# A change to a kernel

A Trainium2 kernel in raw Bass. Each change is traced through the code before it is run; then its result is given, and at the end why.

## The inputs

From the reference program:

~~~python
kernel_name = 'mk_flamingo_gated_d1_seqx_r8_4a3878'
~~~

The reference program's inputs, by name, type and shape:

~~~text
x: float32 [16, 128, 128]
ctx_1024: float32 [16, 128, 128]
g_xattn: float32 [1]
g_ffn: float32 [1]
L0_xattn_Wq: float32 [128, 128]
L0_xattn_bq: float32 [128]
L0_xattn_Wk: float32 [128, 128]
L0_xattn_bk: float32 [128]
L0_xattn_Wv: float32 [128, 128]
L0_xattn_bv: float32 [128]
L0_xattn_Wo: float32 [128, 128]
L0_xattn_bo: float32 [128]
L0_ffn_gate_w: float32 [128, 8]
L0_ffn_gate_b: float32 [8]
L0_ffn_w1: float32 [8, 128, 512]
L0_ffn_b1: float32 [8, 512]
L0_ffn_w2: float32 [8, 512, 128]
L0_ffn_b2: float32 [8, 128]
~~~

## The kernel

This version passes the check below. Parts that the changes do not touch are left out, as marked.

~~~python
import numpy as np
import concourse.bass as bass
from concourse import mybir
from contextlib import ExitStack
SEQS, QLEN, D = 16, 128, 128
HEADS, HD = 16, 8
EXPERTS, HID = 8, 512
TOKENS = SEQS * QLEN
P = 128
CHUNK = 4
CT = CHUNK * QLEN
CHUNKS = SEQS // CHUNK
PAIRS = HEADS // 2
TERMS = 6
SLOTS = 8
HALVES = 2
ROWS = 64
RING = 2
NPART = 3
VW = HD + 1
VZ = 2 * VW
HC = HID // P
CAP = TOKENS + P
TILES = TOKENS // P + EXPERTS - 1
XW = D + EXPERTS
RW = 144
SCALE_AT, SHIFT_AT, TOKEN_AT = XW, XW + 1, XW + 2
# ... lines 28 to 33 stand in the diff
LATE = TILES - EARLY
FIRST_PACK = (("wk", D), ("bk", 1), ("wq", D), ("bq", 1), ("ident", P), ("bv", 1))
VALUE_PACK = (("wv", D),)
LATE_PACK = (("wo", D), ("wog", EXPERTS), ("gate_w", EXPERTS), ("centre", P), ("wo_rows", D), ("bo_col", 1),
             ("expert_no", EXPERTS), ("region", EXPERTS), ("upto", EXPERTS * EXPERTS), ("tiles_no", TILES),
             ("token_no", SEQS), ("row_no", 1), ("spare", RW))
HALF_PACK = (("identb", P), ("before", P))
ROW_PACK = (("bo", D), ("bog", EXPERTS), ("gate_b", EXPERTS), ("gates", 2))
TERM_PARTS = {"q": (0, 1, 2, 0, 1, 0), "k": (0, 0, 0, 1, 1, 2)}
def build(nc, io):
    fp32, bf16 = mybir.dt.float32, mybir.dt.bfloat16
    i32, u32 = mybir.dt.int32, mybir.dt.uint32
    ALU, ACT, AX = mybir.AluOpType, mybir.ActivationFunctionType, mybir.AxisListType
    ds = bass.ds
    rows_dram = nc.dram_tensor("rows_dram", [EXPERTS * CAP + P, RW], fp32, kind="Internal").ap()
    with ExitStack() as ctx:
        def sb(name, shape, dt=fp32):
            return ctx.enter_context(nc.sbuf_tensor(name, shape, dt))
        def sem(name):
            return ctx.enter_context(nc.semaphore(name))
        packs = {n: sb(f"{n}_pack", [P, sum(w for _, w in fields)], dt)
                 for n, fields, dt in (("first", FIRST_PACK, fp32), ("value", VALUE_PACK, fp32), ("late", LATE_PACK, fp32),
                                       ("half", HALF_PACK, bf16), ("row", ROW_PACK, fp32))}
        def field(pack, fields, name, width=None):
            at = 0
# ... lines 59 to 68 left out
        identb, before = (field("half", HALF_PACK, n) for n, _ in HALF_PACK)
# ... lines 70 to 95 left out
        probs = [sb(f"probs{u}", [P, HALVES, 2, CHUNK, P]) for u in range(2)]
        oT = [sb(f"oT{u}", [P, HALVES, P]) for u in range(2)]
# ... lines 98 to 101 left out
        logit, top, shifted, escore, hit = (sb(n, E3) for n in ("logit", "top", "shifted", "escore", "hit"))
        found = sb("found", E3, u32)
        best2 = sb("best2", [P, SEQS, 2])
        chosenb = [sb(f"chosenb{g}", [P, GROUP + 1, EXPERTS], bf16) for g in range(GROUPS)]
        apart, lead, pickno, esum, erec, w_a, w_b, weight, place = (
            sb(n, [P, SEQS]) for n in ("apart", "lead", "pickno", "esum", "erec", "w_a", "w_b", "weight", "place"))
# ... lines 108 to 114 left out
        bases, limit, limit_step = sb("bases", [P, GROUPS, EXPERTS]), sb("limit", [P, EXPERTS + 1]), sb("limit_step", [P, EXPERTS])
# ... lines 116 to 134 left out
        pairs = [ctx.enter_context(nc.psum_tensor(f"pair{i}", [P, 2 * CT], fp32)) for i in range(3)]
        act_bank, dve_bank = (ctx.enter_context(nc.psum_tensor(f"bank{i}", [P, CT], fp32)) for i in (6, 7))
        bank = [pair[:, k * CT:(k + 1) * CT] for pair in pairs for k in range(2)]
        bank += [act_bank[:, :], dve_bank[:, :]]
        pv_out = act_bank[:, 0:HALVES * P].rearrange("p (t q) -> p t q", t=HALVES)
        heads_turned = act_bank[:, 256:384]
        max_turned = act_bank[0:4 * PAIRS, 384:384 + P // 2].bitcast(bf16)
        pv_turned = dve_bank[:, 0:HALVES * P]
        projected = dve_bank[:, 256:256 + XW]
        gate_x = dve_bank[:, 392:392 + CHUNK * EXPERTS]
        ranks = dve_bank[:, 424:424 + (GROUP + 1) * EXPERTS].rearrange("p (t e) -> p t e", e=EXPERTS)
# ... lines 146 to 166 left out
        s_s2, s_exp, s_pv, s_ot, s_ott = (sem(n) for n in (
            "shifted_halves_ready", "probs_halves_ready", "pv_done", "pv_evacuated", "pv_transposed"))
        s_rs, s_norm, s_ht, s_htc, s_wo, s_x1 = (sem(n) for n in (
            "sums_inverted", "heads_normalised", "heads_transposed", "headsT_ready", "output_projected", "x1_ready"))
        s_st2, s_ag2, s_veps2, s_rstd2 = (sem(n) for n in ("x1_stats_ready", "x1_moments_ready", "x1_veps_ready", "x1_rstd_ready"))
        s_shift, s_gexp, s_oh, s_rank, s_routed = (sem(n) for n in (
            "gate_logits_shifted", "gate_exp_ready", "choice_ready", "ranks_ready", "row_places_ready"))
        s_scat, s_scat_last = sem("first_rows_scattered"), sem("last_rows_scattered")
        s_base = sem("next_group_bases_ready")
# ... lines 176 to 184 left out
        class Order:
            def __init__(self, eng, s):
                self.eng, self.sem, self.n, self.at = eng, s, 0, {}
            def after(self, ins):
                self.mark(ins, None)
                self.eng.wait_ge(self.sem, self.n)
            def mark(self, ins, what):
                self.n += 1
                ins.then_inc(self.sem, 1)
                self.at[what] = self.n
# ... lines 195 to 208 left out
        FRONT_K, FRONT_Q, FRONT_G = {2: 2, 6: 3}, {3: 2, 7: 3}, {4: 2, 8: 3}
        ROUTE, PLACE = {9: 0, 13: 1}, {11: 0}
        def items(n):
            return [n - lag if 0 <= n - lag < SEQS else None for lag in (0, LAG_MT, LAG_S2, LAG_PV, LAG_HT)]
        def pair_uses():
            for n in range(SEQS):
                q, _, s, _, _ = items(n)
                for t in range(HALVES):
                    if s is not None:
                        yield "shifted", s, t
                    if q is not None:
                        yield "score", q, t
                if n in FRONT_K:
                    yield "k", FRONT_K[n], 0
                if n in FRONT_Q:
                    yield "q", FRONT_Q[n], 0
        uses = list(pair_uses())
        home = {use: k % 3 for k, use in enumerate(uses)}
        ahead = {use: uses[k - 3] if k >= 3 else ("start", k, 0) for k, use in enumerate(uses)}
        for k, s in enumerate(range(SEQS - LAG_S2, SEQS)):
            for t, last in enumerate((("score", SEQS - 1, 0), ("shifted", SEQS - LAG_S2 - 1, 1))):
                home["shifted", s, t] = home[last]
                ahead["shifted", s, t] = ("shifted", s - 1, t) if k else last
        spare_pair = home["score", SEQS - 1, 1]
# ... lines 233 to 238 stand in the diff
                return bank[{"k": (0, 3), "q": (2, 5)}[n][c]]
            return bank[2 * home[n, c, 0]]
        def turned_bank(c):
            return bank[(1, 4)[c]] if c < 2 else bank[2 * home["k", c, 0] + 1]
        def value_bank(c):
            return bank[6] if c < 2 else bank[2 * home["q", c, 0] + 1]
        def group(g):
            return slice(g * GROUP, (g + 1) * GROUP)
        def out_place(t):
            if t < EARLY - 1:
                return bank[6][:, t * D:(t + 1) * D]
            return bank[5 + (t - EARLY + 1) % 2][:, 0:D]
        block = ctx.enter_context(nc.Block())
        @block.sync
        def _(sp):
            def load_x(c):
                sp.dma_start(x[:, chunk(c), 0:D], io["x"][:, chunk(c), :]).then_inc(s_xin[c], 16)
            def load_ctx(c):
                sp.dma_start(ctxT[:, c * CT:(c + 1) * CT], io["ctxT"][:, c * CT:(c + 1) * CT]).then_inc(s_cin[c], 16)
            def slots(c):
                zeros = io["zeros"].to_broadcast([2 * HD, PAIRS * CT])
                for n, slot, source in (("k", 6, io["minus"]), ("k", 7, zeros), ("q", 6, zeros), ("q", 7, zeros)):
                    sp.dma_start(stack[n][slot:P:SLOTS, c].rearrange("r g t -> r (g t)"), source).then_inc(s_slots[c], 16)
            def fill(n, c, k):
# ... lines 263 to 311 left out
            sp.wait_ge(s_scat, 16 * (SEQS - GROUP))
# ... lines 313 to 316 left out
            sp.wait_ge(s_scat_last, 16 * GROUP)
# ... lines 318 to 321 left out
        def _(pool):
# ... lines 323 to 358 left out
            def powers2(g):
                pool.wait_ge(s_veps2, g + 1)
                G.tensor_tensor(rstd2[:, group(g)], veps2[:, group(g)], power[:, group(g)], ALU.pow).then_inc(s_rstd2, 1)
            def scatter(seqs):
                for t in seqs:
                    pool.wait_ge(s_routed, t // GROUP + 1)
                    pool.indirect_dma_start(rows_dram, bass.IndirectOffsetOnAxis(ap=rowpos[:, t:t + 1], axis=0),
                                            routed[:, t, :], None).then_inc(s_scat if t < SEQS - GROUP else s_scat_last, 16)
            def split_max(n):
                pool.wait_ge(s_mx, HALVES * (n + 1))
# ... lines 369 to 434 left out
        def _(act):
# ... lines 436 to 485 left out
            def exponent(s, t):
                if t == 0:
                    wait(act, s_pv, s - 1)
                act.wait_ge(s_s2, HALVES * s + t + 1)
                A(probs[s % 2][:, t].rearrange("p h g q -> p (h g q)"), pairs[home["shifted", s, t]][:, :], ACT.Exp,
                  scale=HD ** -0.5).then_inc(s_exp, 1)
            def gate_exp(g):
                act.wait_ge(s_shift, g + 1)
                A(escore[:, group(g), :], shifted[:, group(g), :], ACT.Exp).then_inc(s_gexp, 1)
# ... lines 495 to 505 left out
            for n in range(SEQS):
# ... lines 507 to 522 left out
                    c, u = seq_of(m)
                    act.wait_ge(s_mtc, m + 1)
                    act.dma_start(qst[6:P:32, c, :, u], nmaxT[m % 2][:, :]).then_inc(s_mrow[m % 4], 16)
                if n - 1 in ROUTE:
                    gate_exp(ROUTE[n - 1])
                if s is not None:
                    exponent(s, 1)
                if n in FRONT_K:
                    high("k", FRONT_K[n])
                    turn_out(FRONT_K[n])
                if n in FRONT_Q:
                    high("q", FRONT_Q[n])
                    values(FRONT_Q[n])
            exponent(13, 0)
            act.wait_ge(s_ht, 12)
            act.wait_ge(s_mt, 16)
            copy_max(15, late_max)
            copy_heads(11, late_heads)
            exponent(13, 1)
            act.wait_ge(s_pv, 13)
            copy_sums(12)
            exponent(14, 0)
            act.wait_ge(s_pv, 14)
            copy_sums(13)
            act.wait_ge(s_ht, 13)
# ... lines 548 to 559 stand in the diff
            copy_heads(14, late_heads)
            act.wait_ge(s_ht, 16)
            copy_heads(15, late_heads)
            def copy_w1(t):
                e = act.value_load(tab[0:1, t:t + 1], min_val=0, max_val=EXPERTS - 1)
                A(w1cur[t % R], wexp[:, ds(e, 1), HC * D:WROW].rearrange("p a w -> p (a w)"), ACT.Copy).then_inc(s_w1, 1)
            def scale_rows(t):
                act.wait_ge(s_tile[t % LOADS], 16 * (t // LOADS + 1))
                wait(act, s_tt, t - R + 1)
                A(scaled[t % R], rows[t][:, 0:D], ACT.Identity, bias=rows[t][:, SHIFT_AT:SHIFT_AT + 1],
                  scale=rows[t][:, SCALE_AT:SCALE_AT + 1]).then_inc(s_z, 1)
            def turn_rows(t):
                act.wait_ge(s_tt, t + 1)
                wait(act, s_up, t - R + 1)
                A(rowsT[t % R], bank[0][:, 0:P], ACT.Copy).then_inc(s_ttc, 1)
            def relu(t):
                act.wait_ge(s_up, t + 1)
                wait(act, s_down, t - R + 1)
                for c in range(HC if t < EARLY else HC - 1):
                    ins = A(hidT[t % R][:, c, :], bank[1 + t % 2][:, c * P:(c + 1) * P], ACT.Relu,
                            bias=w1cur[t % R][:, HID + c:HID + c + 1])
                ins.then_inc(s_ra, 1)
            act.wait_ge(s_taba, 1)
# ... lines 583 to 590 stand in the diff
                    scale_rows(t + 1)
                if t < TILES:
                    turn_rows(t)
                if t > 0:
                    relu(t - 1)
                if t + 1 == EARLY:
                    scale_rows(t + 1)
        @block.vector
        def _(dve):
            order = Order(dve, s_chain)
            V = nc.vector
            V.memset(onesb[:, :], 1.0).then_inc(s_ones, 1)
            V.memset(qst[:, 0].rearrange("p g t -> p (g t)").bitcast(fp32), 0.0).then_inc(s_clear["q"], 1)
            for g in range(GROUPS):
                V.memset(chosenb[g][:, GROUP, :], 0.0)
            V.memset(done[:, EXPERTS:EXPERTS + 1], 0.0)
            V.memset(again[:, 0:EARLY], 0)
            V.memset(limit[:, EXPERTS:EXPERTS + 1], float(EXPERTS * CAP + P))
            V.memset(routed[:, :, SCALE_AT:RW], 0.0)
            def first_stats(c):
                dve.wait_ge(s_xin[c], 16)
                for b in range(c * CHUNK, (c + 1) * CHUNK):
                    ins = V.bn_stats(stats[:, b, :], x[:, b, 0:D])
                order.after(ins)
# ... lines 615 to 638 left out
            V.tensor_copy(gwc[:, :], bank[7][:, 0:EXPERTS]).then_inc(s_gwc, 1)
# ... lines 640 to 647 left out
            def first_gates():
                dve.wait_ge(s_gox, 1)
                V.tensor_copy(wog, bank[7][:, 8:16])
                dve.wait_ge(s_row, 16)
                V.tensor_copy(bog, bank[7][:, 16:24]).then_inc(s_wog, 1)
                dve.wait_ge(s_shift1, 2)
                x_gate(0, bank[7][:, 64:96])
                x_gate(1, bank[7][:, 96:128])
                dve.wait_ge(s_gates, 1)
            turned = pv_turned.rearrange("p (j w) -> p j w", w=32)[:, :, 0:VZ].rearrange("p j (r d) -> p j r d", r=2)
            def maxima(q, t):
                if t == 0:
                    wait(dve, s_nm, q - 1)
                dve.wait_ge(s_s1, HALVES * q + t + 1)
                V.reduce_max(smax[q % 2][:, :, CHUNK * t:CHUNK * (t + 1)],
                             pairs[home["score", q, t]][:, :].rearrange("p (h g k) -> p h g k", h=2, g=CHUNK), axis=AX.X)\
# ... lines 664 to 670 left out
            def second_veps(g):
                dve.wait_ge(s_ag2, GROUP * (g + 1))
                V.tensor_scalar(veps2[:, group(g)], mv2[:, group(g), 1], EPS, None, ALU.add).then_inc(s_veps2, 1)
            GE = [P, GROUP, EXPERTS]
# ... lines 675 to 678 left out
            def scale_logits(g):
                dve.wait_ge(s_rstd2, g + 1)
                of = group(g)
                order.mark(V.tensor_tensor(logit[:, of, :], routed[:, of, D:XW], wide(rstd2[:, of]), ALU.mult), "logit")
            def bias_logits(g):
                of = group(g)
                order.need("logit")
                order.mark(V.tensor_tensor(logit[:, of, :], logit[:, of, :], all_rows(gate_b), ALU.add), "logit")
            def sort_logits(g):
                order.need("logit")
                for t in range(g * GROUP, (g + 1) * GROUP):
                    ins = V.max(top[:, t, :], logit[:, t, :])
                order.mark(ins, "top")
            def shift_logits(g):
                of = group(g)
                order.need("top")
                V.tensor_tensor(shifted[:, of, :], top[:, of, :], top[:, of, 0:1].to_broadcast(GE), ALU.subtract)\
                 .then_inc(s_shift, 1)
            def find_experts(g):
                order.need("top")
                for t in range(g * GROUP, (g + 1) * GROUP):
                    ins = V.max_index(found[:, t, :], top[:, t, :], logit[:, t, :])
                order.mark(ins, "found")
            def take_best(g):
                of = group(g)
                order.need("found")
                order.mark(V.tensor_copy(best2[:, of, :], found[:, of, 0:2]), "best")
            def how_far_apart(g):
                of = group(g)
                order.need("best")
# ... lines 709 to 717 stand in the diff
                order.need("lead")
                order.mark(V.scalar_tensor_tensor(out=pickno[:, of], in0=lead[:, of], scalar=0.0, in1=best2[:, of, 0],
                                                  op0=ALU.max, op1=ALU.add), "pick")
            def mark_choice(g):
                order.need("pick")
                V.tensor_tensor(chosenb[g][:, 0:GROUP, :], all_rows(expert_no), wide(pickno[:, group(g)]), ALU.is_equal)\
# ... lines 724 to 729 stand in the diff
                order.mark(V.scalar_tensor_tensor(out=w_b[:, of], in0=lead[:, of], scalar=0.0, in1=escore[:, of, 0],
                                                  op0=ALU.is_le, op1=ALU.mult), "sums")
            def invert_sums(g):
                of = group(g)
                order.need("sums")
                V.reciprocal(erec[:, of], esum[:, of])
                order.mark(V.tensor_tensor(weight[:, of], w_a[:, of], w_b[:, of], ALU.add), "weight")
            def weigh_rows(g):
                of = group(g)
                order.need("weight")
                order.mark(V.tensor_tensor(weight[:, of], weight[:, of], erec[:, of], ALU.mult), "weight")
            def scale_rows(g):
                of = group(g)
                order.need("weight")
                order.mark(V.tensor_tensor(routed[:, of, SCALE_AT], weight[:, of], rstd2[:, of], ALU.mult), "scale")
            def shift_rows(g):
                of = group(g)
                order.need("scale")
                V.scalar_tensor_tensor(out=routed[:, of, SHIFT_AT], in0=mv2[:, of, 0], scalar=-1.0, in1=routed[:, of, SCALE_AT],
                                       op0=ALU.mult, op1=ALU.mult)
            def choose(g):
                scale_logits(g)
                bias_logits(g)
                sort_logits(g)
                shift_logits(g)
                find_experts(g)
                take_best(g)
                how_far_apart(g)
            def weigh(g):
                take_lead(g)
                pick_later(g)
                mark_choice(g)
                sum_scores(g)
                invert_sums(g)
                weigh_rows(g)
                scale_rows(g)
# ... lines 766 to 772 stand in the diff
            def keep_chosen(g):
                of = group(g)
                order.need("hit")
                order.mark(V.tensor_tensor(hit[:, of, :], hit[:, of, :], chosenb[g][:, 0:GROUP, :], ALU.mult), "hit")
            def sum_places(g):
                of = group(g)
                order.need("hit")
                order.mark(V.reduce_sum(place[:, of], hit[:, of, :], axis=AX.X), "place")
            def round_places(g):
# ... lines 782 to 792 stand in the diff
                order.after(V.tensor_tensor(tab8[:, :, :], upto, of_each.unsqueeze(1).to_broadcast(E88), ALU.mult))
                order.after(V.reduce_sum(ends[:, :], tab8[:, :, :], axis=AX.X))
                order.after(V.tensor_tensor(past[:, 0:tiles, :], ends[:, :].unsqueeze(1).to_broadcast(shape),
                                            tiles_no[:, 0:tiles].unsqueeze(2).to_broadcast(shape), ALU.is_le))
                order.after(V.reduce_sum(tile_e[:, 0:tiles], past[:, 0:tiles, :], axis=AX.X))
                if tiles == LATE:
                    V.tensor_tensor(past_limit[:, :, :], past[:, :, :], limit_step[:, :].unsqueeze(1).to_broadcast(shape), ALU.mult)
                order.after(V.tensor_tensor(past[:, 0:tiles, :], past[:, 0:tiles, :],
                                            adjust[:, :].unsqueeze(1).to_broadcast(shape), ALU.mult))
                order.after(V.reduce_sum(tile_r[:, 0:tiles], past[:, 0:tiles, :], axis=AX.X))
            def early_counts():
                dve.wait_ge(s_base, GROUPS - 1)
                order.after(V.tensor_tensor(count_i[:, :], base(GROUPS - 1), region, ALU.subtract))
                order.after(V.tensor_scalar(count_i[:, :], count_i[:, :], 7, None, ALU.arith_shift_right))
                order.after(V.tensor_copy(full[:, :], count_i[:, :]))
                order.after(V.tensor_scalar(adjust[:, :], full[:, :], -float(P), float(CAP), ALU.mult, ALU.add))
            def early_table():
                past_ends(EARLY, full[:, :])
                V.tensor_scalar(tab[:, 0:EARLY], tile_e[0:1, 0:EARLY], float(EXPERTS - 1), None, ALU.min)
                order.after(V.tensor_scalar(tile_at[:, 0:EARLY], tiles_no[:, 0:EARLY], float(P), float(P), ALU.mult, ALU.add))
                V.tensor_tensor(tab[:, TILES:TILES + EARLY], tile_at[0:1, 0:EARLY], tile_r[0:1, 0:EARLY], ALU.add).then_inc(s_taba, 1)
            def early_done():
                order.after(V.tensor_tensor(behind[:, :], full[:, :], ends[:, :], ALU.subtract))
                order.after(V.tensor_scalar(behind[:, :], behind[:, :], float(EARLY), 0.0, ALU.add, ALU.max))
                order.after(V.tensor_tensor(done[:, 0:EXPERTS], behind[:, :], full[:, :], ALU.min))
                order.after(V.tensor_tensor(behind[:, :], done[:, 1:EXPERTS + 1], done[:, 0:EXPERTS], ALU.subtract))
                V.tensor_scalar(first_at[:, :], done[:, 0:1], float(P), float(P), ALU.mult, ALU.add)
            def late_table():
                dve.wait_ge(s_base, GROUPS)
# ... lines 822 to 838 left out
            def weighted_heads(v):
# ... lines 840 to 842 left out
                V.tensor_tensor(heads_out[:, :, :, :], turned[:, :, :, 0:HD],
                                rsum[:, :, :].unsqueeze(3).to_broadcast([P, PAIRS, 2, HD]), ALU.mult).then_inc(s_norm, 1)
# ... lines 845 to 848 left out
            for n in range(SEQS):
# ... lines 850 to 862 left out
                if g3 is not None:
                    keep_chosen(g3)
                    scale_rows(g3)
# ... lines 866 to 869 left out
                if g3 is not None:
                    sum_places(g3)
                    shift_rows(g3)
# ... lines 873 to 879 left out
                if g2 is not None:
                    sum_scores(g2)
                if g3 is not None:
                    round_places(g3)
# ... lines 884 to 889 left out
                if g2 is not None:
                    invert_sums(g2)
# ... lines 892 to 903 left out
                if n in PLACE:
                    dve.wait_ge(s_rank, PLACE[n] + 1)
# ... lines 906 to 915 left out
                if g2 is not None:
                    add_bases(g2)
                    weigh_rows(g2)
# ... lines 919 to 922 left out
            weigh_rows(1)
            moments(10)
            gather_moments(10)
            dve.wait_ge(s_rank, 2)
            add_bases(1)
            scale_rows(1)
            dve.wait_ge(s_wo, 12)
            add_x(11, late_projected)
            keep_chosen(1)
            shift_rows(1)
            moments(11)
            sum_places(1)
            gather_moments(11)
            round_places(1)
            second_veps(2)
            dve.wait_ge(s_ott, 13)
            weighted_heads(12)
            dve.wait_ge(s_ott, 14)
            weighted_heads(13)
            scale_logits(2)
            dve.wait_ge(s_wo, 13)
            add_x(12, late_projected)
            bias_logits(2)
            moments(12)
            sort_logits(2)
            gather_moments(12)
            shift_logits(2)
            find_experts(2)
            take_best(2)
            how_far_apart(2)
# ... lines 953 to 992 stand in the diff
            def copy_w1(t, e):
                wait(dve, s_up, t - R + 1)
                wait(dve, s_ra, t - R + 1)
                V.tensor_copy(w1cur[t % R], wexp[:, ds(e, 1), HC * D:WROW].rearrange("p a w -> p (a w)")).then_inc(s_w1, 1)
            def add_b2(t, e):
                dve.wait_ge(s_tile[t % LOADS], 16 * (t // LOADS + 1))
                V.tensor_tensor(result[t], rows[t][:, 0:D], b2g[:, ds(e, 1), :].rearrange("p a d -> p (a d)"), ALU.add)\
                 .then_inc(s_xb2, 1)
            def relu(t):
                dve.wait_ge(s_up, t + 1)
                dve.wait_ge(s_w1, t + 1)
                c = HC - 1
                V.tensor_scalar(hidT[t % R][:, c, :], bank[3 + t % 2][:, 0:P], w1cur[t % R][:, HID + c:HID + c + 1], 0.0,
                                ALU.add, ALU.max).then_inc(s_rv, 1)
            def add_out(t):
                dve.wait_ge(s_down, max(t + 1, EARLY - 1))
                dve.wait_ge(s_xb2, t + 1)
                V.scalar_tensor_tensor(out=result[t], in0=out_place(t), scalar=gates[:, 1:2], in1=result[t],
                                       op0=ALU.mult, op1=ALU.add).then_inc(s_res, 1)
            dve.wait_ge(s_tabb, 1)
            dve.wait_ge(s_b2g, 1)
            dve.wait_ge(s_w1, EARLY)
            AHEAD = 2
            for t in range(EARLY, EARLY + AHEAD):
# ... lines 1017 to 1031 left out
        def _(pe):
# ... lines 1033 to 1052 left out
            def keep_warm(times, where=bank[5]):
                for k in range(times):
                    M(where, onesb[:, :], onesb[:, 0:1].to_broadcast([P, CT]), start=True, stop=True)
            pe.wait_ge(s_ones, 1)
            keep_warm(WARM)
            pe.wait_ge(s_first, 16)
            project_k(0)
            keep_warm(6)
# ... lines 1061 to 1063 left out
            keep_warm(3)
            project_q(0)
            pe.wait_ge(s_late, 16)
            M(bank[7][:, 0:EXPERTS], centre, gate_w, start=True, stop=True).then_inc(s_gwp, 1)
# ... lines 1068 to 1071 left out
            M(bank[7][:, 8:16], wo_rows, gwc[:, :], start=True, stop=True)
            M(bank[7][:, 16:24], bo_col.to_broadcast([P, P]), gwc[:, :], start=True, stop=True)
            gate_of_x(0, bank[7][:, 64:96])
            pe.wait_ge(s_xn["pool"], 1)
            turn_x(1)
            keep_warm(3)
# ... lines 1078 to 1080 left out
            def pair_free(use):
                kind, k, t = ahead[use]
                if kind == "score":
                    pe.wait_ge(s_mx, HALVES * k + t + 1)
                elif kind == "shifted":
                    pe.wait_ge(s_exp, HALVES * k + t + 1)
# ... lines 1087 to 1098 left out
                else:
                    pe.wait_ge(s_rest["q"], 2)
                    pe.wait_ge(s_xtc, 2)
            def scores(q, t):
                c, u = seq_of(q)
                if q % CHUNK == 0 and t == 0:
                    for n in "kq":
                        pe.wait_ge(s_stack[n][c], ALL_STACK)
                    pe.wait_ge(s_slots[c], 64 if c else 16)
                pair_free(("score", q, t))
                out = pairs[home["score", q, t]]
                for g in range(CHUNK * t, CHUNK * (t + 1)):
                    for hp in range(2):
                        at = CT * hp + P * (g % CHUNK)
                        ins = M(out[:, at:at + P], qst[rows64(hp), c, g, u], kst[rows64(hp), c, g, u], start=True, stop=True)
                ins.then_inc(s_s1, 1)
            def shifted_scores(s, t):
                c, u = seq_of(s)
                if t == 0:
                    pe.wait_ge(s_mrow[s % 4], 16 * (s // 4 + 1))
                pair_free(("shifted", s, t))
                out = pairs[home["shifted", s, t]]
                for g in range(CHUNK * t, CHUNK * (t + 1)):
                    for hp in range(2):
# ... lines 1123 to 1129 stand in the diff
                    ins = M(ranks[:, b + 1:, :], onesb[:, :], chosenb[g][:, b:b + 1, :].to_broadcast([P, GROUP - b, EXPERTS]),
                            start=False, stop=b == GROUP - 1)
                ins.then_inc(s_rank, 1)
            def weigh_values(v, pv_out=pv_out):
                pe.wait_ge(s_exp, HALVES * (v + 1))
                pe.wait_ge(s_vc, v // CHUNK + 1)
                for half in range(HALVES):
                    for r in range(2):
                        for j in range(CHUNK):
                            ins = M(pv_out[32 * j:32 * j + VZ, half, :], vall[:, v, CHUNK * half + j, VZ * r:VZ * (r + 1)],
                                    probs[v % 2][:, half, r, j, :], start=r == 0, stop=r == 1)
                ins.then_inc(s_pv, 1)
            def turn_max(m, out=max_turned):
                pe.wait_ge(s_nm, m + 1)
                T(out, nmax[m % 2][:, :, :, :].rearrange("p h s g -> p (h s g)"), identb).then_inc(s_mt, 1)
            def turn_heads(h, out=heads_turned):
                pe.wait_ge(s_norm, h + 1)
                T(out, heads_out[:, :, :, :].rearrange("p j r d -> p (j r d)"), ident).then_inc(s_ht, 1)
            def turn_sums(v):
                pe.wait_ge(s_ot, v + 1)
                for half in range(HALVES):
                    ins = T(pv_turned[:, half * P:(half + 1) * P], oT[v % 2][:, half, :], ident)
                ins.then_inc(s_ott, 1)
            def project_out(h, out=projected):
                pe.wait_ge(s_htc, h + 1)
                M(out, headsT[:, :], wox, start=True, stop=True).then_inc(s_wo, 1)
            for n in range(SEQS):
# ... lines 1157 to 1175 left out
                if n == 0:
                    pe.wait_ge(s_vc, 1)
                    project_v(1)
                    gate_of_x(1, bank[7][:, 96:128]).then_inc(s_gox, 1)
# ... lines 1180 to 1191 left out
                if v is not None or h is not None or n in FRONT_G or n in PLACE:
                    pe.wait_ge(s_vc, 2)
                    wait(pe, s_norm, n - LAG_PV)
                    wait(pe, s_x1, n - LAG_HT)
                    wait(pe, s_xg, len([k for k in FRONT_G if k < n]) + 2)
                    wait(pe, s_base, len([k for k in PLACE if k < n]))
# ... lines 1198 to 1203 left out
                if n in PLACE:
                    rank(PLACE[n])
            shifted_scores(13, 0)
            shifted_scores(13, 1)
            pe.wait_ge(s_mx, HALVES * SEQS)
            turn_max(15, late_max)
            turn_heads(11, late_heads)
            pe.wait_ge(s_ot, 12)
            pe.wait_ge(s_mtc, 15)
            pe.wait_ge(s_htc, 11)
            weigh_values(12)
            pe.wait_ge(s_norm, 12)
            pe.wait_ge(s_x1, 11)
            rank(1)
            project_out(11, late_projected)
            shifted_scores(14, 0)
            shifted_scores(14, 1)
            pe.wait_ge(s_base, 2)
            turn_sums(12)
            weigh_values(13)
            pe.wait_ge(s_mtc, 16)
            turn_heads(12, late_heads)
            turn_sums(13)
            pe.wait_ge(s_x1, 12)
            project_out(12, late_projected)
            shifted_scores(15, 0)
            turn_heads(13, late_heads)
# ... lines 1231 to 1245 stand in the diff
            project_out(14, late_projected)
            pe.wait_ge(s_htc, 15)
            turn_heads(15, late_heads)
# ... lines 1249 to 1260 stand in the diff
                wait(pe, s_ttc, t)
                T(bank[0][:, 0:P], scaled[t % R], ident).then_inc(s_tt, 1)
            def up(t):
                pe.wait_ge(s_ttc, t + 1)
                pe.wait_ge(s_w1, t + 1)
                wait(pe, s_ra, t - 1)
                wait(pe, s_rv, t - 1 - EARLY)
                for c in range(HC):
                    out = bank[1 + t % 2][:, c * P:(c + 1) * P] if t < EARLY or c < HC - 1 else bank[3 + t % 2][:, 0:P]
                    ins = M(out, w1cur[t % R][:, c * P:(c + 1) * P], rowsT[t % R], start=True, stop=True)
                ins.then_inc(s_up, 1)
            def down(t):
                if t == EARLY:
                    pe.wait_ge(s_tabb, 1)
                e = pe.value_load(tab[0:1, t:t + 1], min_val=0, max_val=EXPERTS - 1)
                if t >= EARLY:
                    pe.wait_ge(s_res, t - 1)
                    pe.wait_ge(s_rv, t - EARLY + 1)
                pe.wait_ge(s_ra, t + 1)
                for c in range(HC):
                    ins = M(out_place(t), hidT[t % R][:, c, :], wexp[:, ds(e, 1), c * D:(c + 1) * D].rearrange("p a d -> p (a d)"),
                            start=c == 0, stop=c == HC - 1)
                ins.then_inc(s_down, 1)
            for t in range(TILES + 2):
                if t < TILES:
# ... lines 1286 to 1291 stand in the diff
           L0_xattn_Wo, L0_xattn_bo, L0_ffn_gate_w, L0_ffn_gate_b, L0_ffn_w1, L0_ffn_b1, L0_ffn_w2, L0_ffn_b2):
    import concourse.bacc as bacc
    from concourse.bass_utils import run_bass_kernel_spmd
    import ml_dtypes
    a = {k: np.asarray(v) for k, v in dict(
        x=x, ctx=ctx_1024, wq=L0_xattn_Wq, bq=L0_xattn_bq, wk=L0_xattn_Wk, bk=L0_xattn_bk, wv=L0_xattn_Wv,
        bv=L0_xattn_bv, wo=L0_xattn_Wo, bo=L0_xattn_bo, gw=L0_ffn_gate_w, gb=L0_ffn_gate_b, w1=L0_ffn_w1,
        b1=L0_ffn_b1, w2=L0_ffn_w2, b2=L0_ffn_b2, gx=g_xattn, gf=g_ffn).items()}
    def by_parity(w):
        return w.reshape(PAIRS, 2, HD, -1).transpose(1, 2, 0, 3).reshape(D, -1)
    f, e = np.float32, np.arange(EXPERTS)
    spare = np.zeros((P, RW), f)
    spare[:, TOKEN_AT] = np.full(P, TOKENS, np.int32).view(f)
    minus = np.zeros((2 * HD, PAIRS * CT), ml_dtypes.bfloat16)
    minus[0:2 * HD:4] = -1
    values = {
        "wq": by_parity(a["wq"]).T, "wk": by_parity(a["wk"]).T, "wv": a["wv"].T, "wo": a["wo"].T,
        "wog": np.zeros((D, EXPERTS), f), "wo_rows": a["wo"], "bo_col": a["bo"][:, None], "bog": np.zeros((1, EXPERTS), f),
        "centre": (np.eye(D) - np.full((D, D), 1 / D)).astype(f),
        "bq": by_parity(a["bq"]), "bk": by_parity(a["bk"]), "bv": a["bv"][:, None], "bo": a["bo"][None],
        "gates": np.concatenate([a["gx"], a["gf"]])[None], "gate_w": a["gw"], "gate_b": a["gb"][None],
        "ident": np.eye(P, dtype=f), "identb": np.eye(P, dtype=ml_dtypes.bfloat16),
        "before": np.triu(np.ones((P, P)), 1).astype(ml_dtypes.bfloat16),
        "expert_no": np.tile(e.astype(f), (P, 1)), "region": np.tile((e * CAP + P).astype(f), (P, 1)),
# ... lines 1316 to 1338 left out
~~~

## The check

Each version is built for the chip and then run in the instruction-level simulator with its race detector on. The run must end, and the outputs must be finite and agree with the reference within bounds. A version can fail by a data race, a semaphore race, a deadlock, NaN or inf, wrong values, a read of memory that it has not written, or a refusal by the build. The simulator fills memory that was never written with NaN and refuses most reads of bytes that still belong to an earlier tile. The race detector takes semaphore waits and drains, with what follows from them, as order. Queue order serves between TensorE's matmuls and transposes, except in the row-tile case below; on another engine it does not order a compute instruction's write after an earlier compute instruction's read, whatever the distance. It also counts as data races, when nothing orders them, two engines on one PSUM bank and 32-partition quadrant, reads included; two matmuls from different row tiles of one tiling mode into one bank and quadrant; and two Pool instructions in which different Q7 cores both read or both write the same 16 partitions, the cores being counted from each operand's start partition. A wait on an engine's compute instruction covers its earlier compute instructions. Most reads of SBUF or PSUM bytes last written under another tensor's name are refused, padding included.

## Change 1, to the kernel above

~~~diff
--- before.py
+++ after.py
@@ -28,6 +28,7 @@
 WROW = HID + HC * D + HC
 WARM = 10
 EPS = 1e-5
+EXP_LEAST = -87.33654475
 GROUP = CHUNK
 GROUPS = SEQS // GROUP
 EARLY = -(-((SEQS - GROUP) * QLEN - EXPERTS * (P - 1)) // P)
@@ -233,6 +234,7 @@
         assert sorted({home["shifted", SEQS - 1, 0], home["shifted", SEQS - 1, 1], spare_pair}) == [0, 1, 2]
         late_turned, late_projected = bank[2 * spare_pair], bank[2 * spare_pair + 1][:, 0:XW]
         late_sums = bank[2 * home["shifted", SEQS - 1, 0]][:, 0:HALVES * P].rearrange("p (t q) -> p t q", t=HALVES)
+        late_ranks = bank[2 * home["shifted", SEQS - 1, 0] + 1][:, 0:(GROUP + 1) * EXPERTS].rearrange("p (t e) -> p t e", e=EXPERTS)
         late_heads, late_max = late_turned[:, 0:P], late_turned[0:4 * PAIRS, P:P + P // 2].bitcast(bf16)
         def front_bank(n, c):
             if c < 2:
@@ -548,12 +550,12 @@
             copy_heads(12, late_heads)
             exponent(14, 1)
             exponent(15, 0)
+            gate_exp(2)
             exponent(15, 1)
             act.wait_ge(s_pv, 15)
             copy_sums(14)
             act.wait_ge(s_ht, 14)
             copy_heads(13, late_heads)
-            gate_exp(2)
             act.wait_ge(s_pv, 16)
             copy_sums(15, late_sums)
             act.wait_ge(s_ht, 15)
@@ -583,8 +585,7 @@
             act.wait_ge(s_wexp, 16 * EXPERTS)
             for t in range(EARLY):
                 copy_w1(t)
-                if t == 1:
-                    gate_exp(GROUPS - 1)
+            gate_exp(GROUPS - 1)
             scale_rows(0)
             for t in range(TILES + 1):
                 if t + 1 < TILES and t + 1 != EARLY:
@@ -709,9 +710,9 @@
                 order.mark(V.tensor_tensor(apart[:, of], best2[:, of, 1], best2[:, of, 0], ALU.subtract), "apart")
             def take_lead(g):
                 of = group(g)
-                dve.wait_ge(s_gexp, g + 1)
+                dve.wait_ge(s_shift, g + 1)
                 order.need("apart")
-                order.mark(V.scalar_tensor_tensor(out=lead[:, of], in0=escore[:, of, 1], scalar=0.0, in1=apart[:, of],
+                order.mark(V.scalar_tensor_tensor(out=lead[:, of], in0=shifted[:, of, 1], scalar=EXP_LEAST, in1=apart[:, of],
                                                   op0=ALU.is_gt, op1=ALU.mult), "lead")
             def pick_later(g):
                 of = group(g)
@@ -724,6 +725,7 @@
                  .then_inc(s_oh, 1)
             def sum_scores(g):
                 of = group(g)
+                dve.wait_ge(s_gexp, g + 1)
                 V.reduce_sum(esum[:, of], escore[:, of, :], axis=AX.X)
                 V.scalar_tensor_tensor(out=w_a[:, of], in0=lead[:, of], scalar=0.0, in1=escore[:, of, 1],
                                        op0=ALU.is_gt, op1=ALU.mult)
@@ -766,7 +768,7 @@
                 shift_rows(g)
             def base(g):
                 return region if g == 0 else bases[:, g, :] if g < GROUPS else limit[:, 0:EXPERTS]
-            def add_bases(g):
+            def add_bases(g, ranks=ranks):
                 of = group(g)
                 order.mark(V.tensor_tensor(hit[:, of, :], ranks[:, 0:GROUP, :], all_rows(base(g)), ALU.add), "hit")
                 V.tensor_tensor(base(g + 1), ranks[:, GROUP, :], base(g), ALU.add).then_inc(s_base, 1)
@@ -782,11 +784,6 @@
                 of = group(g)
                 order.need("place")
                 V.tensor_copy(rowpos[:, of], place[:, of]).then_inc(s_routed, 1)
-            def to_places(g):
-                add_bases(g)
-                keep_chosen(g)
-                sum_places(g)
-                round_places(g)
             E88 = [P, EXPERTS, EXPERTS]
             def past_ends(tiles, of_each):
                 shape = [P, tiles, EXPERTS]
@@ -953,40 +950,43 @@
             take_lead(2)
             pick_later(2)
             mark_choice(2)
+            sum_scores(2)
+            invert_sums(2)
+            weigh_rows(2)
+            dve.wait_ge(s_rank, 3)
+            add_bases(2, late_ranks)
+            scale_rows(2)
+            keep_chosen(2)
+            shift_rows(2)
+            sum_places(2)
+            round_places(2)
+            early_counts()
             dve.wait_ge(s_ott, 15)
-            dve.wait_ge(s_rank, 3)
             weighted_heads(14)
-            add_bases(2)
-            sum_scores(2)
-            keep_chosen(2)
-            invert_sums(2)
-            sum_places(2)
             dve.wait_ge(s_wo, 14)
             add_x(13, late_projected)
-            weigh_rows(2)
             moments(13)
-            scale_rows(2)
             gather_moments(13)
-            shift_rows(2)
-            round_places(2)
+            early_table()
             dve.wait_ge(s_ott, 16)
             weighted_heads(15)
             dve.wait_ge(s_wo, 15)
             add_x(14, late_projected)
             moments(14)
             gather_moments(14)
-            early_counts()
+            early_done()
             dve.wait_ge(s_wo, 16)
             add_x(15, late_projected)
             moments(SEQS - 1)
             gather_moments(SEQS - 1)
             second_veps(GROUPS - 1)
-            early_table()
             choose(GROUPS - 1)
-            early_done()
             weigh(GROUPS - 1)
             dve.wait_ge(s_rank, GROUPS)
-            to_places(GROUPS - 1)
+            add_bases(GROUPS - 1)
+            keep_chosen(GROUPS - 1)
+            sum_places(GROUPS - 1)
+            round_places(GROUPS - 1)
             late_table()
             def expert_of(t):
                 return dve.value_load(tab[0:1, t:t + 1], min_val=0, max_val=EXPERTS - 1)
@@ -1123,7 +1123,7 @@
                         at = CT * hp + P * (g % CHUNK)
                         ins = M(out[:, at:at + P], kst[rows64(hp), c, g, u], qst[rows64(hp), c, g, u], start=True, stop=True)
                 ins.then_inc(s_s2, 1)
-            def rank(g):
+            def rank(g, ranks=ranks):
                 pe.wait_ge(s_oh, g + 1)
                 M(ranks, before, chosenb[g][:, :, :], start=True, stop=False)
                 for b in range(GROUP):
@@ -1231,15 +1231,15 @@
             shifted_scores(15, 1)
             pe.wait_ge(s_ot, 14)
             weigh_values(14)
+            pe.wait_ge(s_exp, HALVES * SEQS - 1)
+            rank(2, late_ranks)
             weigh_values(15, late_sums)
             pe.wait_ge(s_norm, 14)
             turn_sums(14)
-            rank(2)
             pe.wait_ge(s_x1, 13)
             project_out(13, late_projected)
             pe.wait_ge(s_htc, 14)
             turn_heads(14, late_heads)
-            pe.wait_ge(s_base, 3)
             pe.wait_ge(s_norm, 15)
             turn_sums(15)
             pe.wait_ge(s_x1, 14)
@@ -1249,12 +1249,8 @@
             pe.wait_ge(s_x1, 15)
             project_out(15, late_projected)
             pe.wait_ge(s_ot, 16)
-            pe.wait_ge(s_veps2, GROUPS)
-            keep_warm(12, bank[2 * home["shifted", SEQS - 1, 0]])
             pe.wait_ge(s_x1, SEQS)
-            pe.wait_ge(s_routed, GROUPS - 1)
-            rank(GROUPS - 1)
-            keep_warm(5, bank[2 * home["shifted", SEQS - 1, 0]])
+            keep_warm(8, bank[2 * home["shifted", SEQS - 1, 0]])
             pe.wait_ge(s_wexp, 16 * EXPERTS)
             def turn_rows(t):
                 pe.wait_ge(s_z, t + 1)
@@ -1286,6 +1282,9 @@
                     turn_rows(t)
                 if 0 < t <= TILES:
                     up(t - 1)
+                if t == 1:
+                    pe.wait_ge(s_norm, SEQS)
+                    rank(GROUPS - 1)
                 if t >= 2:
                     down(t - 2)
 def kernel(x, ctx_1024, g_xattn, g_ffn, L0_xattn_Wq, L0_xattn_bq, L0_xattn_Wk, L0_xattn_bk, L0_xattn_Wv, L0_xattn_bv,
~~~

### Trace

1. Hunks in order.
- Constants: `EXP_LEAST` is added.
- Shared views: `late_ranks`, 40 fp32 columns of `bank[2 * home["shifted", 15, 0] + 1]`.
- ACT tail: `gate_exp(2)` moves to just after `exponent(15, 0)`.
- ACT tiles: `gate_exp(3)` moves after all `copy_w1` calls.
- DVE `take_lead`: waits on `s_shift` and reads `shifted`, not `escore`.
- DVE `sum_scores`: gains the `s_gexp` wait.
- `add_bases` and `rank` take a `ranks` parameter; `to_places` is inlined.
- DVE tail: group 2 routing and `early_counts` move before `weighted_heads(14)`; `early_table` and `early_done` move up.
- PE tail: `rank(2, late_ranks)` follows `weigh_values(14)` behind `s_exp`; the waits on `s_base` 3, `s_veps2` and `s_routed` go; `keep_warm` shrinks.
- PE loop: `rank(3)` moves to t == 1, behind `s_norm` 16.

2. Constants. GROUP = 4, GROUPS = 4. EARLY = ceil((1536 - 1016)/128) = 5, TILES = 23, LATE = 18. `late_ranks` is 5*8 = 40 columns, 160 bytes inside one 2 KiB bank, and splits into [P, 5, 8] as `ranks` does. It is part of the same pair tensor the scores use, so the owner name does not change. No new storage is allocated.

3. Is the bank of `late_ranks` free when PE writes it? It is the second half of the pair holding `shifted(15, 0)`. That pair's last reader is `exponent(15, 0)`, the increment numbered 2*15 + 1 = 31 of `s_exp`. PE has `pe.wait_ge(s_exp, HALVES * SEQS - 1)`, which is 31. `exponent(15, 1)` may still run, but it reads the pair of `("shifted", 12, 1)`; the assert says the three pairs differ. DVE maxima on it are finished: PE waited `s_mx` 32 earlier. The bank is free.

4. Who uses that bank afterwards? `weigh_values(15, late_sums)` and `keep_warm(8, ...)` write bank 2*home, the other half of the pair. `late_projected` and `late_heads` lie in the spare pair. DVE reads `late_ranks` in `add_bases(2, late_ranks)` behind `dve.wait_ge(s_rank, 3)`. The next PE write there can only come in the tile loop, after `pe.wait_ge(s_x1, SEQS)`; `add_x(15)` is issued after `add_bases(2)` on DVE, and a wait on an instruction covers earlier ones. No bank collision arises, which the Trainium skill's PSUM page counts per bank and 32-partition quadrant, reads included.

5. Accumulation bits: the first matmul of `rank` has `start=True` across all 40 columns, the next ones are `start=False` within them, and no other group is open in the bank. The skill's PSUM page has the first flagged matmul clear the whole bank's bits; no partial sum is lost, since the scores were consumed.

6. Removed `pe.wait_ge(s_base, 3)` before `turn_sums(15)`: it held bank 7 while DVE read `ranks` for group 2. Group 2 now lives elsewhere; group 1's read is covered by `pe.wait_ge(s_base, 2)`, still printed. `turn_sums(15)` keeps `s_norm` 15 for the read by `weighted_heads(14)`. Likewise the `s_routed` 3 wait protected nothing left in bank 7.

7. `rank(3)` writes bank 7 columns 424 to 463. Last DVE read there is `weighted_heads(15)`, which `pe.wait_ge(s_norm, SEQS)` covers; ACT does not read bank 7 in the printed tail. `add_bases(3)` waits `s_rank` 4. Loop writes go to banks 0 to 6 (`out_place` gives 5 or 6), so DVE's read meets no matmul. `mark_choice(3)` is waited through `s_oh` 4.

8. Does the moved group 2 chain deadlock? `rank(2)` needs `s_oh` 3 from `mark_choice(2)`. Before that DVE needs `s_ott` 14, `s_wo` 13 and `s_rstd2` 3: `turn_sums(13)` and `project_out(12)` precede `shifted_scores(15, 0)` on PE, and `powers2(2)` needs `second_veps(2)`, issued earlier. `take_lead(2)` waits only on DVE's own increments, `s_shift` 3 and the one marked "apart". `sum_scores(2)` waits `s_gexp` 3: ACT's `gate_exp(2)` follows `exponent(15, 0)`, which needs `s_s2` 31 and `s_pv` 14, both from PE before `rank(2)`. PE's `s_exp` 31 precedes `gate_exp(2)`, and `gate_exp(2)` needs `s_shift` 3, issued before `mark_choice(2)`. No circle.

9. After that DVE runs `early_counts`, whose `s_base` 3 comes from `add_bases(2)`. Its `s_ott` 15 needs PE `weigh_values(15)`, hence `s_exp` 32; `exponent(15, 1)` follows `gate_exp(2)` on ACT. `turn_sums(14)` needs `s_ot` 15, given after `s_pv` 15. `project_out(13)` needs `s_x1` 13 (`add_x(12)`, earlier) and `s_htc` 14 (`copy_heads(13)`). `turn_heads(14)` needs `s_norm` 15, and DVE reaches `weighted_heads(14)`. All advance.

10. Does group 3 circle through the tile loop? PE at t = 0 needs `s_z` 1 from ACT `scale_rows(0)`, which now sits behind `gate_exp(3)`. That needs `s_shift` 4 from `choose(3)`, which needs `s_wo` 16 and `s_rstd2` 4, both ahead of the loop. ACT also needs `s_taba` from `early_table`, now before `weighted_heads(15)`. At t = 1, `turn_rows(1)` and `up(0)` need ACT's `scale_rows(1)`, `turn_rows(0)` and five `copy_w1`. Row loads need `s_scat` 192, fed by group 2's `s_routed` 3. `rank(3)` then needs `s_oh` 4, and `mark_choice(3)` precedes the `s_gexp` 4 wait. The loads before `s_scat_last` are left out, but the printed waits place early ones after `s_scat`.

11. Same-engine hazards. Is `shifted` visible when DVE reads it back? The skill's VectorE page says the drain does not make a read-after-write safe; `dve.wait_ge(s_shift, g + 1)` does, for its own increment g + 1. `lead` in `sum_scores` is covered by `order.need("lead")` in `pick_later`. `weight`, `scale`, `hit`, `place` keep their own marks in the interleaving, each needed by name. `shift_rows(2)` precedes `round_places(2)`, whose `s_routed` covers it for the scatter. `early_done` reads `ends` and `full`, both passed by `order.after` waits, and `first_at` is followed by waited chains before `late_table`.

12. Values: `escore > 0` became `shifted > -87.33654475`, the log of the least normal fp32. For ordinary logits both hold; a difference needs a gap between the two best logits near 87. `shifted[:, of, 1]` has the shape of `escore[:, of, 1]`. `EXP_LEAST` is an fp32 immediate.

13. PE waits removed before `keep_warm(8)`: `s_ot` 16 stays and covers ACT's read of `late_sums`; `up` writing other banks is covered by `s_x1` 16 and `s_htc` from the last projections.

14. Weighing: no fault was found. The riskiest new access is `rank(2, late_ranks)` into a score bank, closed before by the `s_exp` 31 wait and after by `s_x1` 16. The remaining doubt lies in unprinted Pool and SP lines. The forecast is a pass.

Verdict before the run: it passes the check (chance of passing: 87 in 100).

### Result

The version passed the check.

## Why change 1 passed

A near version failed with a data race:

~~~text
PsumBankConflict: PSUM bank conflict (core 0): PE WRITE(bank7) and the earlier DVE READ(bank7) both use PSUM bank 7, partitions 0-31, and nothing orders them: the earlier instruction is DVE instruction #251 and engine PE is only synchronized with DVE instructions through #243.
Prior Instruction I-2056 : DVE TensorTensor out=[dt.float32@bases_set+24:[[32, 128], [1, 8]]] in=[dt.float32@bank7_set+456:[[512, 128], [1, 8]], dt.float32@bases_set+16:[[32, 128], [1, 8]]] op=AluOpType.add  update:S[next_group_bases_ready]++1
[cut]
~~~

From that version to this one (the hunks that bear on the fault; 2 others are left out):

~~~diff
--- before.py
+++ after.py
@@ -235,4 +235,5 @@
         late_turned, late_projected = bank[2 * spare_pair], bank[2 * spare_pair + 1][:, 0:XW]
         late_sums = bank[2 * home["shifted", SEQS - 1, 0]][:, 0:HALVES * P].rearrange("p (t q) -> p t q", t=HALVES)
+        late_ranks = bank[2 * home["shifted", SEQS - 1, 0] + 1][:, 0:(GROUP + 1) * EXPERTS].rearrange("p (t e) -> p t e", e=EXPERTS)
         late_heads, late_max = late_turned[:, 0:P], late_turned[0:4 * PAIRS, P:P + P // 2].bitcast(bf16)
         def front_bank(n, c):
@@ -768,5 +769,5 @@
             def base(g):
                 return region if g == 0 else bases[:, g, :] if g < GROUPS else limit[:, 0:EXPERTS]
-            def add_bases(g):
+            def add_bases(g, ranks=ranks):
                 of = group(g)
                 order.mark(V.tensor_tensor(hit[:, of, :], ranks[:, 0:GROUP, :], all_rows(base(g)), ALU.add), "hit")
@@ -959,5 +955,5 @@
             weigh_rows(2)
             dve.wait_ge(s_rank, 3)
-            add_bases(2)
+            add_bases(2, late_ranks)
             scale_rows(2)
             keep_chosen(2)
@@ -1125,5 +1124,5 @@
                         ins = M(out[:, at:at + P], kst[rows64(hp), c, g, u], qst[rows64(hp), c, g, u], start=True, stop=True)
                 ins.then_inc(s_s2, 1)
-            def rank(g):
+            def rank(g, ranks=ranks):
                 pe.wait_ge(s_oh, g + 1)
                 M(ranks, before, chosenb[g][:, :, :], start=True, stop=False)
@@ -1233,7 +1232,8 @@
             pe.wait_ge(s_ot, 14)
             weigh_values(14)
+            pe.wait_ge(s_exp, HALVES * SEQS - 1)
+            rank(2, late_ranks)
+            weigh_values(15, late_sums)
             pe.wait_ge(s_norm, 14)
-            rank(2)
-            weigh_values(15, late_sums)
             turn_sums(14)
             pe.wait_ge(s_x1, 13)
@@ -1241,5 +1241,4 @@
             pe.wait_ge(s_htc, 14)
             turn_heads(14, late_heads)
-            pe.wait_ge(s_base, 3)
             pe.wait_ge(s_norm, 15)
             turn_sums(15)
@@ -1285,4 +1284,5 @@
                     up(t - 1)
                 if t == 1:
+                    pe.wait_ge(s_norm, SEQS)
                     rank(GROUPS - 1)
                 if t >= 2:
~~~

The easiest place to break was `rank(2)`, moved ahead of the last turns of sums while `rank(3)` moved into the tile loop. `add_bases(g)` ends with a DVE read of `ranks[:, GROUP, :]`, and `ranks` lies in bank 7 beside `pv_turned` and `projected`. The rule, from the message and the PSUM page: two engines on one bank and 32-partition quadrant need an order, reads included.

In the near version group 2's ranks stayed in bank 7. The message shows that read: out `bases_set+24` is `bases[:, 3, :]`, so g = 2, and in `bank7_set+456` is 424 + 32. The PE write is cut off, but the only PE write to bank 7 between `rank(2)` and `pe.wait_ge(s_base, 3)` there is `turn_sums(14)`. Ahead of it stood `pe.wait_ge(s_norm, 14)`, which covers `weighted_heads(13)`, and the `s_oh` 3 wait inside `rank(2)`, which covers `mark_choice(2)`. By the printed code `mark_choice(2)` is eight DVE instructions before the read, as #243 is before #251. Both waits cover only instructions issued before `add_bases(2)`; `pe.wait_ge(s_base, 3)` came only later.

Here `add_bases(2, late_ranks)` reads a score bank. PE may write it because `pe.wait_ge(s_exp, HALVES * SEQS - 1)` waits for 31, the increment of `exponent(15, 0)`. Group 3 still uses bank 7, and `pe.wait_ge(s_norm, SEQS)` before `rank(GROUPS - 1)` orders it after `weighted_heads(15)`.

On a chip. No chip run of this version is shown, and a pass in the simulator leaves that open.

The trace in hindsight. The forecast was right. Steps 3, 4 and 6 decided it: the bank is free at `s_exp` 31, and bank 7 no longer holds group 2's ranks.

Step 4 is true: `keep_warm(8, bank[2 * home["shifted", SEQS - 1, 0]])` writes the other bank of the pair, and the order through `s_x1` 16 holds for whatever bank the tile loop writes.

Step 7 is true: `add_x(15, late_projected)` reads the spare pair, so `weighted_heads(15)` is the last DVE read of bank 7 before `rank(3)`.

Steps 8 and 10 rest partly on left-out Pool and SP lines; the pass settles the deadlock doubt in simulation. Whether the inputs reach step 12's gap near 87 is not shown.

To carry over. When a matmul whose PSUM output another engine reads is moved earlier, check that each later PE write into that bank waits for that read, and that a bank borrowed instead is released by its last reader.
